# Rebalancing the hi/lo split fields per group, the engine that makes the low parts, and the sync queue's waits before each chunk load

A Trainium2 kernel in raw Bass, reviewed for correctness before it was run.

## The reference

~~~python
import numpy as np
import jax
import jax.numpy as jnp
def _softmax(x, axis=-1):
    return jax.nn.softmax(x, axis=axis)
def _gelu(x):
    return jax.nn.gelu(x, approximate=True)
def _silu(x):
    return jax.nn.silu(x)
def _sigmoid(x):
    return jax.nn.sigmoid(x)
def _layernorm(x, axis=-1, eps=1e-05):
    m = jnp.mean(x, axis=axis, keepdims=True)
    v = jnp.var(x, axis=axis, keepdims=True)
    return (x - m) / jnp.sqrt(v + eps)
def _scatter_add(tgt, idx, src, axis=0):
    return tgt.at[idx].add(src)
def _segment_sum(src, seg, n):
    return jax.ops.segment_sum(src, seg, n)
kernel_name = 'mk_dlrm_tower_d1_rec_r8_524a89'
def setup_inputs(seed: int=0):
    np.random.seed(seed)
    _w = jnp.asarray
    def _rec_inputs():
        import jax
        import jax.numpy as jnp
        _tk = jax.random.key(seed)
        dense_ctx = jax.random.normal(jax.random.fold_in(_tk, 190), (512, 16), jnp.float32)
        ids = jnp.stack([jax.random.randint(jax.random.fold_in(_tk, 200 + f), (512,), 0, v, jnp.int32) for f, v in enumerate([1250, 1250, 125000, 1250, 1250, 125000, 125000, 12500, 125000, 1000, 1000, 125000, 1000, 1250, 1000, 12500, 1250, 125000, 1000, 12500, 12500, 12500, 1000, 12500, 12500, 1000, 12500, 1000, 125000, 1000, 1000, 1250, 1000, 1250, 12500, 1250, 1250, 1000, 12500])], axis=1)
        tbl_0 = 0.05 * jax.random.normal(jax.random.fold_in(_tk, 500 + 0), (1250, 16), jnp.float32)
        tbl_1 = 0.05 * jax.random.normal(jax.random.fold_in(_tk, 500 + 1), (1250, 16), jnp.float32)
        tbl_2 = 0.05 * jax.random.normal(jax.random.fold_in(_tk, 500 + 2), (125000, 16), jnp.float32)
        tbl_3 = 0.05 * jax.random.normal(jax.random.fold_in(_tk, 500 + 3), (1250, 16), jnp.float32)
        tbl_4 = 0.05 * jax.random.normal(jax.random.fold_in(_tk, 500 + 4), (1250, 16), jnp.float32)
        tbl_5 = 0.05 * jax.random.normal(jax.random.fold_in(_tk, 500 + 5), (125000, 16), jnp.float32)
        tbl_6 = 0.05 * jax.random.normal(jax.random.fold_in(_tk, 500 + 6), (125000, 16), jnp.float32)
        tbl_7 = 0.05 * jax.random.normal(jax.random.fold_in(_tk, 500 + 7), (12500, 16), jnp.float32)
        tbl_8 = 0.05 * jax.random.normal(jax.random.fold_in(_tk, 500 + 8), (125000, 16), jnp.float32)
        tbl_9 = 0.05 * jax.random.normal(jax.random.fold_in(_tk, 500 + 9), (1000, 16), jnp.float32)
        tbl_10 = 0.05 * jax.random.normal(jax.random.fold_in(_tk, 500 + 10), (1000, 16), jnp.float32)
        tbl_11 = 0.05 * jax.random.normal(jax.random.fold_in(_tk, 500 + 11), (125000, 16), jnp.float32)
        tbl_12 = 0.05 * jax.random.normal(jax.random.fold_in(_tk, 500 + 12), (1000, 16), jnp.float32)
        tbl_13 = 0.05 * jax.random.normal(jax.random.fold_in(_tk, 500 + 13), (1250, 16), jnp.float32)
        tbl_14 = 0.05 * jax.random.normal(jax.random.fold_in(_tk, 500 + 14), (1000, 16), jnp.float32)
        tbl_15 = 0.05 * jax.random.normal(jax.random.fold_in(_tk, 500 + 15), (12500, 16), jnp.float32)
        tbl_16 = 0.05 * jax.random.normal(jax.random.fold_in(_tk, 500 + 16), (1250, 16), jnp.float32)
        tbl_17 = 0.05 * jax.random.normal(jax.random.fold_in(_tk, 500 + 17), (125000, 16), jnp.float32)
        tbl_18 = 0.05 * jax.random.normal(jax.random.fold_in(_tk, 500 + 18), (1000, 16), jnp.float32)
        tbl_19 = 0.05 * jax.random.normal(jax.random.fold_in(_tk, 500 + 19), (12500, 16), jnp.float32)
        tbl_20 = 0.05 * jax.random.normal(jax.random.fold_in(_tk, 500 + 20), (12500, 16), jnp.float32)
        tbl_21 = 0.05 * jax.random.normal(jax.random.fold_in(_tk, 500 + 21), (12500, 16), jnp.float32)
        tbl_22 = 0.05 * jax.random.normal(jax.random.fold_in(_tk, 500 + 22), (1000, 16), jnp.float32)
        tbl_23 = 0.05 * jax.random.normal(jax.random.fold_in(_tk, 500 + 23), (12500, 16), jnp.float32)
        tbl_24 = 0.05 * jax.random.normal(jax.random.fold_in(_tk, 500 + 24), (12500, 16), jnp.float32)
        tbl_25 = 0.05 * jax.random.normal(jax.random.fold_in(_tk, 500 + 25), (1000, 16), jnp.float32)
        tbl_26 = 0.05 * jax.random.normal(jax.random.fold_in(_tk, 500 + 26), (12500, 16), jnp.float32)
        tbl_27 = 0.05 * jax.random.normal(jax.random.fold_in(_tk, 500 + 27), (1000, 16), jnp.float32)
        tbl_28 = 0.05 * jax.random.normal(jax.random.fold_in(_tk, 500 + 28), (125000, 16), jnp.float32)
        tbl_29 = 0.05 * jax.random.normal(jax.random.fold_in(_tk, 500 + 29), (1000, 16), jnp.float32)
        tbl_30 = 0.05 * jax.random.normal(jax.random.fold_in(_tk, 500 + 30), (1000, 16), jnp.float32)
        tbl_31 = 0.05 * jax.random.normal(jax.random.fold_in(_tk, 500 + 31), (1250, 16), jnp.float32)
        tbl_32 = 0.05 * jax.random.normal(jax.random.fold_in(_tk, 500 + 32), (1000, 16), jnp.float32)
        tbl_33 = 0.05 * jax.random.normal(jax.random.fold_in(_tk, 500 + 33), (1250, 16), jnp.float32)
        tbl_34 = 0.05 * jax.random.normal(jax.random.fold_in(_tk, 500 + 34), (12500, 16), jnp.float32)
        tbl_35 = 0.05 * jax.random.normal(jax.random.fold_in(_tk, 500 + 35), (1250, 16), jnp.float32)
        tbl_36 = 0.05 * jax.random.normal(jax.random.fold_in(_tk, 500 + 36), (1250, 16), jnp.float32)
        tbl_37 = 0.05 * jax.random.normal(jax.random.fold_in(_tk, 500 + 37), (1000, 16), jnp.float32)
        tbl_38 = 0.05 * jax.random.normal(jax.random.fold_in(_tk, 500 + 38), (12500, 16), jnp.float32)
        _rk = jax.random.fold_in(_tk, 7)
        W_top1 = 0.05 * jax.random.normal(jax.random.fold_in(_tk, 801), (400, 512), jnp.float32)
        W_top2 = 0.0441942 * jax.random.normal(jax.random.fold_in(_tk, 802), (512, 256), jnp.float32)
        W_top3 = 0.0625 * jax.random.normal(jax.random.fold_in(_tk, 803), (256, 1), jnp.float32)
        b_top1 = jnp.zeros((512,), jnp.float32)
        b_top2 = jnp.zeros((256,), jnp.float32)
        return (dense_ctx, ids, tbl_0, tbl_1, tbl_2, tbl_3, tbl_4, tbl_5, tbl_6, tbl_7, tbl_8, tbl_9, tbl_10, tbl_11, tbl_12, tbl_13, tbl_14, tbl_15, tbl_16, tbl_17, tbl_18, tbl_19, tbl_20, tbl_21, tbl_22, tbl_23, tbl_24, tbl_25, tbl_26, tbl_27, tbl_28, tbl_29, tbl_30, tbl_31, tbl_32, tbl_33, tbl_34, tbl_35, tbl_36, tbl_37, tbl_38, W_top1, b_top1, W_top2, b_top2, W_top3)
    dense_ctx, ids, tbl_0, tbl_1, tbl_2, tbl_3, tbl_4, tbl_5, tbl_6, tbl_7, tbl_8, tbl_9, tbl_10, tbl_11, tbl_12, tbl_13, tbl_14, tbl_15, tbl_16, tbl_17, tbl_18, tbl_19, tbl_20, tbl_21, tbl_22, tbl_23, tbl_24, tbl_25, tbl_26, tbl_27, tbl_28, tbl_29, tbl_30, tbl_31, tbl_32, tbl_33, tbl_34, tbl_35, tbl_36, tbl_37, tbl_38, W_top1, b_top1, W_top2, b_top2, W_top3 = _rec_inputs()
    def _L0_rec_setup():
        import jax, jax.numpy as jnp
        import numpy as np
        M_FIELDS = 39
        EMB_D = 16
        UNITS = [128, 128, 128]
        BATCH = 256
        def _cin_forward(x, ws, bs):
            b, m, D = x.shape
            prev = x
            logit = []
            for k in range(len(ws)):
                h = prev.shape[1]
                z = jnp.einsum('bmd,bhd->bdmh', x, prev).reshape(b, D, m * h)
                t = jnp.einsum('bdc,co->bdo', z, ws[k]) + bs[k]
                t = jnp.transpose(t, (0, 2, 1))
                norm = jnp.sqrt(jnp.sum(t * t, axis=(-2, -1), keepdims=True))
                t = t / norm
                logit.append(t)
                prev = t
            return jnp.sum(jnp.concatenate(logit, axis=1), axis=-1)
        key = jax.random.key(seed)
        ks = jax.random.split(key, 4)
        x = jax.random.normal(ks[0], (BATCH, M_FIELDS, EMB_D), dtype=jnp.float32)
        w0 = jax.random.normal(ks[1], (M_FIELDS * M_FIELDS, UNITS[0]), dtype=jnp.float32) * 0.05
        w1 = jax.random.normal(ks[2], (UNITS[0] * M_FIELDS, UNITS[1]), dtype=jnp.float32) * 0.05
        w2 = jax.random.normal(ks[3], (UNITS[1] * M_FIELDS, UNITS[2]), dtype=jnp.float32) * 0.05
        b0 = jnp.zeros((UNITS[0],), dtype=jnp.float32)
        b1 = jnp.zeros((UNITS[1],), dtype=jnp.float32)
        b2 = jnp.zeros((UNITS[2],), dtype=jnp.float32)
        return {'x': x, 'w0': w0, 'w1': w1, 'w2': w2, 'b0': b0, 'b1': b1, 'b2': b2}
    _L0_rec_all = _L0_rec_setup()
    _L0_rec_in = {k: v for k, v in _L0_rec_all.items() if k in ('w0', 'w1', 'w2', 'b0', 'b1', 'b2')}
    del _L0_rec_all
    return {'dense_ctx': dense_ctx, 'ids': ids, 'tbl_0': tbl_0, 'tbl_1': tbl_1, 'tbl_2': tbl_2, 'tbl_3': tbl_3, 'tbl_4': tbl_4, 'tbl_5': tbl_5, 'tbl_6': tbl_6, 'tbl_7': tbl_7, 'tbl_8': tbl_8, 'tbl_9': tbl_9, 'tbl_10': tbl_10, 'tbl_11': tbl_11, 'tbl_12': tbl_12, 'tbl_13': tbl_13, 'tbl_14': tbl_14, 'tbl_15': tbl_15, 'tbl_16': tbl_16, 'tbl_17': tbl_17, 'tbl_18': tbl_18, 'tbl_19': tbl_19, 'tbl_20': tbl_20, 'tbl_21': tbl_21, 'tbl_22': tbl_22, 'tbl_23': tbl_23, 'tbl_24': tbl_24, 'tbl_25': tbl_25, 'tbl_26': tbl_26, 'tbl_27': tbl_27, 'tbl_28': tbl_28, 'tbl_29': tbl_29, 'tbl_30': tbl_30, 'tbl_31': tbl_31, 'tbl_32': tbl_32, 'tbl_33': tbl_33, 'tbl_34': tbl_34, 'tbl_35': tbl_35, 'tbl_36': tbl_36, 'tbl_37': tbl_37, 'tbl_38': tbl_38, 'W_top1': W_top1, 'b_top1': b_top1, 'W_top2': W_top2, 'b_top2': b_top2, 'W_top3': W_top3, 'L0_rec_w0': _L0_rec_in['w0'], 'L0_rec_w1': _L0_rec_in['w1'], 'L0_rec_w2': _L0_rec_in['w2'], 'L0_rec_b0': _L0_rec_in['b0'], 'L0_rec_b1': _L0_rec_in['b1'], 'L0_rec_b2': _L0_rec_in['b2']}
def reference(dense_ctx, ids, tbl_0, tbl_1, tbl_2, tbl_3, tbl_4, tbl_5, tbl_6, tbl_7, tbl_8, tbl_9, tbl_10, tbl_11, tbl_12, tbl_13, tbl_14, tbl_15, tbl_16, tbl_17, tbl_18, tbl_19, tbl_20, tbl_21, tbl_22, tbl_23, tbl_24, tbl_25, tbl_26, tbl_27, tbl_28, tbl_29, tbl_30, tbl_31, tbl_32, tbl_33, tbl_34, tbl_35, tbl_36, tbl_37, tbl_38, W_top1, b_top1, W_top2, b_top2, W_top3, L0_rec_w0, L0_rec_w1, L0_rec_w2, L0_rec_b0, L0_rec_b1, L0_rec_b2):
    import jax
    import jax.numpy as jnp
    def _L0_rec_ref(x, w0, w1, w2, b0, b1, b2):
        import jax, jax.numpy as jnp
        import numpy as np
        M_FIELDS = 39
        EMB_D = 16
        UNITS = [128, 128, 128]
        BATCH = 256
        def _cin_forward(x, ws, bs):
            b, m, D = x.shape
            prev = x
            logit = []
            for k in range(len(ws)):
                h = prev.shape[1]
                z = jnp.einsum('bmd,bhd->bdmh', x, prev).reshape(b, D, m * h)
                t = jnp.einsum('bdc,co->bdo', z, ws[k]) + bs[k]
                t = jnp.transpose(t, (0, 2, 1))
                norm = jnp.sqrt(jnp.sum(t * t, axis=(-2, -1), keepdims=True))
                t = t / norm
                logit.append(t)
                prev = t
            return jnp.sum(jnp.concatenate(logit, axis=1), axis=-1)
        return _cin_forward(x, [w0, w1, w2], [b0, b1, b2])
    e = jnp.stack([tbl_0[ids[:, 0]], tbl_1[ids[:, 1]], tbl_2[ids[:, 2]], tbl_3[ids[:, 3]], tbl_4[ids[:, 4]], tbl_5[ids[:, 5]], tbl_6[ids[:, 6]], tbl_7[ids[:, 7]], tbl_8[ids[:, 8]], tbl_9[ids[:, 9]], tbl_10[ids[:, 10]], tbl_11[ids[:, 11]], tbl_12[ids[:, 12]], tbl_13[ids[:, 13]], tbl_14[ids[:, 14]], tbl_15[ids[:, 15]], tbl_16[ids[:, 16]], tbl_17[ids[:, 17]], tbl_18[ids[:, 18]], tbl_19[ids[:, 19]], tbl_20[ids[:, 20]], tbl_21[ids[:, 21]], tbl_22[ids[:, 22]], tbl_23[ids[:, 23]], tbl_24[ids[:, 24]], tbl_25[ids[:, 25]], tbl_26[ids[:, 26]], tbl_27[ids[:, 27]], tbl_28[ids[:, 28]], tbl_29[ids[:, 29]], tbl_30[ids[:, 30]], tbl_31[ids[:, 31]], tbl_32[ids[:, 32]], tbl_33[ids[:, 33]], tbl_34[ids[:, 34]], tbl_35[ids[:, 35]], tbl_36[ids[:, 36]], tbl_37[ids[:, 37]], tbl_38[ids[:, 38]]], axis=1)
    z = _L0_rec_ref(e, L0_rec_w0, L0_rec_w1, L0_rec_w2, L0_rec_b0, L0_rec_b1, L0_rec_b2)
    z = z.reshape(z.shape[0], -1)
    h = jnp.concatenate([z, dense_ctx], axis=1)
    h = jnp.maximum(h @ W_top1 + b_top1, 0.0)
    h = jnp.maximum(h @ W_top2 + b_top2, 0.0)
    y = h @ W_top3
    return y
_drawn_inputs = setup_inputs
def setup_inputs(seed=0):
    import zlib
    import numpy as np
    out = dict(_drawn_inputs(seed))
    spreads = {'b_top1': (0.0, 0.1),
     'b_top2': (0.0, 0.1),
     'L0_rec_b0': (0.0, 0.1),
     'L0_rec_b1': (0.0, 0.1),
     'L0_rec_b2': (0.0, 0.1)}
    factors = {'tbl_0': 8.0,
     'tbl_1': 8.0,
     'tbl_2': 8.0,
     'tbl_3': 8.0,
     'tbl_4': 8.0,
     'tbl_5': 8.0,
     'tbl_6': 8.0,
     'tbl_7': 8.0,
     'tbl_8': 8.0,
     'tbl_9': 8.0,
     'tbl_10': 8.0,
     'tbl_11': 8.0,
     'tbl_12': 8.0,
     'tbl_13': 8.0,
     'tbl_14': 8.0,
     'tbl_15': 8.0,
     'tbl_16': 8.0,
     'tbl_17': 8.0,
     'tbl_18': 8.0,
     'tbl_19': 8.0,
     'tbl_20': 8.0,
     'tbl_21': 8.0,
     'tbl_22': 8.0,
     'tbl_23': 8.0,
     'tbl_24': 8.0,
     'tbl_25': 8.0,
     'tbl_26': 8.0,
     'tbl_27': 8.0,
     'tbl_28': 8.0,
     'tbl_29': 8.0,
     'tbl_30': 8.0,
     'tbl_31': 8.0,
     'tbl_32': 8.0,
     'tbl_33': 8.0,
     'tbl_34': 8.0,
     'tbl_35': 8.0,
     'tbl_36': 8.0,
     'tbl_37': 8.0,
     'tbl_38': 8.0,
     'L0_rec_w0': 5.954,
     'L0_rec_w1': 8.0,
     'L0_rec_w2': 8.0}
    for name, (base, spread) in spreads.items():
        noise = np.random.default_rng([zlib.crc32(name.encode()), seed]).standard_normal(out[name].shape)
        drawn = base * np.exp(spread * noise) if base else spread * noise
        out[name] = jnp.asarray(drawn.astype(out[name].dtype))
    for name, factor in factors.items():
        out[name] = (out[name] * factor).astype(out[name].dtype)
    return out
~~~

## The kernel before

This version passed the check below.

~~~python
import concourse.bass as bass
import numpy as np
from concourse import mybir
from contextlib import ExitStack
FIELDS = 39
EMB = 16
BATCH = 512
UNITS = 128
TOP1, TOP2 = 512, 256
CB = 32
CHUNKS = BATCH // CB
ROWS = CB * EMB
GATHERS = 10
SLOT_FIELDS = 128 // CB
LAST_SLOTS = FIELDS * CB - (GATHERS - 1) * 128
OFFSETS = (FIELDS + 1) // 2
PER_TILE = 128 // FIELDS
PAIR_TILES = -(-OFFSETS // PER_TILE)
PAIR_ROWS = PER_TILE * FIELDS
LAST_PAIR_ROWS = (OFFSETS - PER_TILE * (PAIR_TILES - 1)) * FIELDS
PAIR_OFFSETS = list(range(1, OFFSETS)) + [0]
GROUP = 3
CIN_GROUPS = [list(range(g, g + GROUP)) for g in range(0, FIELDS, GROUP)]
PAIR_GROUPS = [[0, 1], [2, 3], [4, 5], [6]]
NG, NP = len(CIN_GROUPS), len(PAIR_GROUPS)
ORDER = [(1, i) for i in range(8)] + [(0, 0)] + [(1, i) for i in range(8, NG)] + \
        [(0, i) for i in range(1, NP)] + [(2, i) for i in range(NG)]
LAST_ORDER = [(k, i) for k, i in ORDER if k]
PER_BODY = len(ORDER)
ROT_PLACE = [0, 2, 0, 4]
ROT_TILES = 5
RING = 5
SPLITS_IN_GROUP = [2, 1, 2, 2, 1, 2, 2, 1, 2, 2, 1, 2, 0]
SPLIT_FIELDS = [GROUP * (g + 1) - 1 - n for g in range(NG) for n in reversed(range(SPLITS_IN_GROUP[g]))]
WHOLE_FIELDS = [m for m in range(FIELDS) if m not in SPLIT_FIELDS]
WEIGHT_ORDER = SPLIT_FIELDS + WHOLE_FIELDS
SPLIT = len(SPLIT_FIELDS)
SPLIT_SLOTS = 4
DMA_SCRATCH = 8192
SPLIT_SEQ = [(k, n) for k in (1, 2) for n in range(SPLIT)]
LOW_ON_VECTOR = [n % 5 == 4 for n in range(SPLIT)]
STAGE_TILES = -(-SPLIT * UNITS // ROWS)
assert len(SPLIT_SEQ) % SPLIT_SLOTS == 0
assert PER_BODY % RING == 0 and FIELDS % GROUP == 0
SCRATCH_FIELDS = FIELDS + 5 * SLOT_FIELDS
def cin_kernel(nc, idx_in, base_in, table, ctx_t, w0a, w0b, w1, w2, b0, b1, b2,
               w_top1, b_top1, w_top2, b_top2, w_top3, out):
    f32, f32r, i32 = mybir.dt.float32, mybir.dt.float32r, mybir.dt.int32
    ALU, ACT, AX = mybir.AluOpType, mybir.ActivationFunctionType, mybir.AxisListType
    F32_MAX = float(np.finfo(np.float32).max)
    scratch = nc.dram_tensor("x_scratch", [CHUNKS, SCRATCH_FIELDS * CB, EMB], f32, kind="Internal").ap()
    with ExitStack() as ctx:
        def sb(name, shape, dt=f32):
            return ctx.enter_context(nc.sbuf_tensor(name, shape, dt))
        def pb(name):
            return ctx.enter_context(nc.psum_tensor(name, [128, 512], f32))
        def sem(name):
            return ctx.enter_context(nc.semaphore(name))
        ids_sb = sb("ids_sb", [128, CHUNKS * GATHERS], i32)
        base_sb = sb("base_sb", [128, GATHERS], i32)
        idx = sb("idx", [128, 2, GATHERS], i32)
        gathered = sb("gathered", [128, 2, GATHERS, EMB])
        x_rep = sb("x_rep", [128, ROWS])
        x_rot = sb("x_rot", [128, ROT_TILES, ROWS])
        x_all = sb("x_all", [128, FIELDS, ROWS])
        z = sb("z", [128, RING, GROUP, ROWS])
        h0 = sb("h0", [128, 3 * BATCH])
        ssq = sb("ssq", [128, 3, CB])
        dsum = sb("dsum", [128, 3, CB])
        root = sb("root", [128, 3, CB])
        r = sb("r", [128, 3, CB])
        ra = sb("ra", [128, 3, CB])
        rb = sb("rb", [128, 3, CB])
        rc = sb("rc", [128, 3, CB])
        ones = sb("ones", [128, 128])
        w0_sb = sb("w0_sb", [128, PAIR_TILES, UNITS])
        w_sb = {k: sb(f"w{k}_sb", [128, len(WHOLE_FIELDS), UNITS]) for k in (1, 2)}
        w_hi = {k: sb(f"w{k}_hi", [128, SPLIT, UNITS], f32r) for k in (1, 2)}
        w_lo = {k: sb(f"w{k}_lo", [128, SPLIT, UNITS], f32r) for k in (1, 2)}
        z_hi = sb("z_hi", [128, SPLIT_SLOTS, ROWS], f32r)
        z_lo = sb("z_lo", [128, SPLIT_SLOTS, ROWS], f32r)
        bias = sb("bias", [128, 3])
        top3_sb = sb("top3_sb", [128, TOP2 // 128])
        btop1_sb = sb("btop1_sb", [128, TOP1 // 128])
        btop2_sb = sb("btop2_sb", [128, TOP2 // 128])
        z_tiles = z[:, :, :, :].rearrange("p s j n -> p (s j) n")
        w0b_sb = z_tiles[:, RING * GROUP - 2:RING * GROUP, :].rearrange("p a (b o) -> p (a b) o", o=UNITS)
        w_raw = {k: x_all[:, FIELDS - k * STAGE_TILES:FIELDS - (k - 1) * STAGE_TILES, :]
                 .rearrange("p a (b o) -> p (a b) o", o=UNITS)[:, 0:SPLIT, :] for k in (1, 2)}
        h1 = x_all[:, 0:TOP1 // 128, :]
        h2 = x_all[:, TOP1 // 128:TOP1 // 128 + TOP2 // 128, :]
        y_sb = x_all[0:1, 6, :]
        top1_sb = x_all[:, 7:10, :]
        top1c_sb = x_all[0:EMB, 10, :]
        ctx_sb = x_all[0:EMB, 11, :]
        top2_sb = x_all[:, 12:14, :].rearrange("p a (b n) -> p (a b) n", n=TOP2)
        acc = [pb("acc0"), pb("acc1"), pb("acc2")]
        norm2 = pb("norm2")
        top_ps = [pb(f"top{n}") for n in range(TOP1 // 128)]
        u = [top_ps[0], top_ps[1], norm2]
        t = [top_ps[2][:, :], top_ps[3][:, :], norm2[:, :]]
        ids_loaded = sem("ids_loaded")
        idx_made = sem("idx_made")
        gather_done = sem("gather_done")
        scratch_written = sem("scratch_written")
        pairs_loaded = [sem(f"pairs_loaded{p}") for p in range(NP)]
        fields_loaded = [sem(f"fields_loaded{g}") for g in range(NG)]
        w0_loaded = sem("w0_loaded")
        w0_folded = sem("w0_folded")
        bias_loaded = sem("bias_loaded")
        w_loaded = {1: sem("w1_loaded"), 2: sem("w2_loaded")}
        top_loaded = sem("top_loaded")
        top_bias_loaded = sem("top_bias_loaded")
        w_split_loaded = {k: sem(f"w{k}_split_loaded") for k in (1, 2)}
        w_hi_made = sem("w_hi_made")
        w_lo_made = sem("w_lo_made")
        hi_ready = sem("hi_ready")
        lo_ready_pool = sem("lo_ready_pool")
        lo_ready_vector = sem("lo_ready_vector")
        ones_made = sem("ones_made")
        z_ready = sem("z_ready")
        z_used = sem("z_used")
        scaled = [None, sem("scaled1"), sem("scaled2")]
        biased = [sem(f"biased{k}") for k in range(3)]
        squared = [sem(f"squared{k}") for k in range(3)]
        values_summed = sem("values_summed")
        summed = [sem(f"summed{k}") for k in range(3)]
        norm_done = sem("norm_done")
        root_done = sem("root_done")
        r_step = sem("r_step")
        h_ready = sem("h_ready")
        h1_ps = sem("h1_ps")
        h1_done = sem("h1_done")
        h2_ps = sem("h2_ps")
        h2_done = sem("h2_done")
        y_ps = sem("y_ps")
        y_done = sem("y_done")
        y_stored = sem("y_stored")
        PARTS = [slice(0, BATCH - CB), slice(BATCH - CB, BATCH)]
        PAIR_LOADS = [sum(PER_TILE * g[0] + kk < OFFSETS for kk in range(PER_TILE)) + (PER_TILE if g[0] == 0 else 0)
                      for g in PAIR_GROUPS]
        R_STEPS = 4
        def group_no(body, i):
            return body * PER_BODY + (NP + i)
        def order_of(body):
            return LAST_ORDER if isinstance(body, int) and body == CHUNKS - 1 else ORDER
        def group_at(body, k, i):
            return order_of(body).index((k, i))
        def groups_through(k, chunk):
            if k == 0:
                return NP if isinstance(chunk, int) and chunk == 0 else \
                    group_no(chunk - 1, group_at(0, 0, NP - 1) + 1)
            return group_no(chunk, group_at(chunk, k, (NG if k else NP) - 1) + 1)
        def splits_of(i):
            return [n for n, m in enumerate(SPLIT_FIELDS) if m // GROUP == i]
        def part_slot(k, n):
            return ((k - 1) * SPLIT + n) % SPLIT_SLOTS
        def split_slot_free(c, k, n):
            before = (k - 1) * SPLIT + n - SPLIT_SLOTS
            if before < 0:
                if isinstance(c, int) and c == 0:
                    return None
                c = c - 1
            k, n = SPLIT_SEQ[before]
            return group_no(c, group_at(c, k, SPLIT_FIELDS[n] // GROUP)) + 1
        def low_no(c, k, n):
            same = [m for m in range(SPLIT) if LOW_ON_VECTOR[m] == LOW_ON_VECTOR[n]]
            return c * (2 * len(same)) + (k - 1) * len(same) + same.index(n)
        def split_no(c, k, n):
            return c * (2 * SPLIT) + (k - 1) * SPLIT + n
        def low_part(eng, engine, c, k, n, done):
            m = SPLIT_FIELDS[n]
            slot = (NP + group_at(c, k, m // GROUP)) % RING
            eng.wait_ge(hi_ready, split_no(c, k, n) + 1)
            engine.tensor_tensor(out=z_lo[:, part_slot(k, n), :], in0=z[:, slot, m % GROUP, :],
                                 in1=z_hi[:, part_slot(k, n), :].bitcast(f32), op=ALU.subtract).then_inc(done, 1)
        def values_through(c):
            return (c + 1) * 3 + (0 if isinstance(c, int) and c == CHUNKS - 1 else 1)
        def over_bodies(eng, body):
            body(0, True, False)
            with eng.Fori(1, CHUNKS - 1) as c:
                body(c, False, False)
            body(CHUNKS - 1, False, True)
        block = ctx.enter_context(nc.Block())
        @block.gpsimd
        def _(pool):
            nc.gpsimd.memset(ones[:, :], 1.0).then_inc(ones_made, 1)
            def make_rows(c, parity):
                nc.gpsimd.tensor_tensor(out=idx[:, parity, :], in0=ids_sb[:, bass.ds(c * GATHERS, GATHERS)],
                                        in1=base_sb[:, :], op=ALU.add).then_inc(idx_made, 1)
            def start_chunk(c, parity, last=False):
                if not (isinstance(c, int) and c < 1):
                    pool.wait_ge(gather_done, c * (16 * GATHERS))
                if not (isinstance(c, int) and c < 2):
                    pool.wait_ge(scratch_written, (c - 1) * 48)
                pool.wait_ge(idx_made, c + 1)
                if not last:
                    make_rows(c + 1, 1 - parity)
            def gather(parity, j):
                n = 128 if j < GATHERS - 1 else LAST_SLOTS
                nc.gpsimd.indirect_dma_start(
                    out=gathered[0:n, parity, j, :], out_offset=None, in_=table[:, :],
                    in_offset=bass.IndirectOffsetOnAxis(ap=idx[0:n, parity, j:j + 1], axis=0)
                ).then_inc(gather_done, 16)
            def body(c, parity, more=True, last=False):
                if more:
                    start_chunk(c + 2, parity, last)
                lows = [(k, n) for k, n in SPLIT_SEQ if not LOW_ON_VECTOR[n]]
                every = len(lows) // GATHERS
                for at, (k, n) in enumerate(lows):
                    low_part(pool, nc.gpsimd, c, k, n, lo_ready_pool)
                    if more and at % every == 0 and at // every < GATHERS:
                        gather(parity, at // every)
            pool.wait_ge(ids_loaded, 32)
            make_rows(0, 0)
            for c in range(2):
                start_chunk(c, c)
                for j in range(GATHERS):
                    gather(c, j)
            body(0, 0)
            with pool.Fori(1, CHUNKS - 4, 2) as c:
                body(c, 1)
                body(c + 1, 0)
            body(CHUNKS - 3, 1, True, True)
            body(CHUNKS - 2, 0, False)
            body(CHUNKS - 1, 1, False)
        @block.sync
        def _(sp):
            def store_chunk(c, parity):
                g = gathered[:, parity, :, :]
                dst = scratch[bass.ds(c, 1), :, :].rearrange("c n e -> (c n) e")
                full = (GATHERS - 1) * 128
                sp.dma_start(dst[0:full, :].rearrange("(j p) e -> p j e", p=128),
                             g[:, 0:GATHERS - 1, :]).then_inc(scratch_written, 16)
                sp.dma_start(dst[full:full + LAST_SLOTS, :].rearrange("(j p) e -> p j e", p=LAST_SLOTS),
                             g[0:LAST_SLOTS, GATHERS - 1:GATHERS, :]).then_inc(scratch_written, 16)
                sp.dma_start(dst[FIELDS * CB:SCRATCH_FIELDS * CB, :].rearrange("(j p) e -> p j e", p=128),
                             g[:, 0:5, :]).then_inc(scratch_written, 16)
            def chunk_rows(c):
                return scratch[bass.ds(c, 1), :, :].rearrange("c (m b) e -> (c m) (b e)", b=CB)
            def load_pairs(c, p):
                rows = chunk_rows(c)
                tiles = PAIR_GROUPS[p]
                for kk in range(PER_TILE):
                    at = slice(kk * FIELDS, (kk + 1) * FIELDS)
                    if p == 0:
                        sp.dma_start(x_rep[at, :], rows[0:FIELDS, :]).then_inc(pairs_loaded[p], 16)
                    offsets = [PAIR_OFFSETS[PER_TILE * t + kk] for t in tiles if PER_TILE * t + kk < OFFSETS]
                    if offsets:
                        first = rows[offsets[0]:offsets[0] + FIELDS, :]
                        window = bass.AP(first.tensor, first.offset,
                                         [[ROWS, FIELDS], [PER_TILE * ROWS, len(offsets)], [1, ROWS]])
                        sp.dma_start(x_rot[at, ROT_PLACE[p]:ROT_PLACE[p] + len(offsets), :],
                                     window).then_inc(pairs_loaded[p], 16)
            def load_fields(c, g):
                rows = chunk_rows(c)[g * GROUP:(g + 1) * GROUP, :].rearrange("m n -> (m n)")
                sp.dma_start(x_all[:, g * GROUP:(g + 1) * GROUP, :].rearrange("p m n -> p (m n)"),
                             rows.partition_broadcast(128)).then_inc(fields_loaded[g], 16)
            sp.dma_start(ids_sb[:, :], idx_in).then_inc(ids_loaded, 16)
            sp.dma_start(base_sb[:, :], base_in).then_inc(ids_loaded, 16)
            sp.wait_ge(gather_done, 16 * GATHERS)
            store_chunk(0, 0)
            sp.wait_ge(scratch_written, 48)
            for p in (0, 1, 3):
                load_pairs(0, p)
            sp.wait_ge(z_ready, 1)
            load_pairs(0, 2)
            for g in range(NG):
                if g == (FIELDS - 2 * STAGE_TILES) // GROUP:
                    sp.wait_ge(w_lo_made, 2)
                load_fields(0, g)
            sp.wait_ge(gather_done, 2 * 16 * GATHERS)
            store_chunk(1, 1)
            def next_chunk(c, more, parity=0):
                sp.wait_ge(scratch_written, (c + 2) * 48)
                sp.wait_ge(z_ready, groups_through(0, c))
                for p in (0, 1, 3):
                    load_pairs(c + 1, p)
                sp.wait_ge(z_ready, group_no(c, group_at(c, 0, 0) + 1))
                load_pairs(c + 1, 2)
                for g in range(NG):
                    sp.wait_ge(z_ready, group_no(c, group_at(c, 2, g) + 1))
                    load_fields(c + 1, g)
                if more:
                    sp.wait_ge(gather_done, (c + 3) * (16 * GATHERS))
                    store_chunk(c + 2, parity)
            next_chunk(0, True)
            with sp.Fori(1, CHUNKS - 3, 2) as c:
                next_chunk(c, True, 1)
                next_chunk(c + 1, True, 0)
            next_chunk(CHUNKS - 3, True, 1)
            next_chunk(CHUNKS - 2, False)
            sp.wait_ge(z_ready, group_no(CHUNKS - 1, group_at(CHUNKS - 1, 2, 4) + 1))
            sp.dma_start(top1_sb, w_top1[0:3 * 128, :].rearrange("(k p) n -> p k n", p=128)).then_inc(top_loaded, 16)
            sp.dma_start(top1c_sb, w_top1[3 * 128:3 * 128 + EMB, :]).then_inc(top_loaded, 16)
            sp.dma_start(ctx_sb, ctx_t).then_inc(top_loaded, 16)
            sp.dma_start(top2_sb, w_top2.rearrange("(k p) n -> p k n", p=128)).then_inc(top_loaded, 16)
            sp.wait_ge(y_done, 1)
            sp.dma_start(out, y_sb[:, :]).then_inc(y_stored, 16)
            sp.wait_ge(y_stored, 16)
        @block.scalar
        def _(act):
            act.dma_start(w0_sb[0:PAIR_ROWS, :, :], w0a).then_inc(w0_loaded, 16)
            act.dma_start(w0b_sb[0:PAIR_ROWS, 0:PAIR_TILES, :], w0b).then_inc(w0_loaded, 16)
            for k, b in enumerate((b0, b1, b2)):
                act.dma_start(bias[:, k:k + 1], b).then_inc(bias_loaded, 16)
            for k, w in ((1, w1), (2, w2)):
                act.dma_start(w_raw[k], w[:, 0:SPLIT, :]).then_inc(w_split_loaded[k], 16)
            act.dma_start(w_sb[1][:, :, :], w1[:, SPLIT:FIELDS, :]).then_inc(w_loaded[1], 16)
            for k in (1, 2):
                act.wait_ge(w_split_loaded[k], 16)
                nc.scalar.activation(w_hi[k][:, :, :], w_raw[k], ACT.Copy).then_inc(w_hi_made, 1)
            act.wait_ge(pairs_loaded[1], PAIR_LOADS[1] * 16)
            act.dma_start(w_sb[2][:, :, :], w2[:, SPLIT:FIELDS, :]).then_inc(w_loaded[2], 16)
            act.dma_start(top3_sb[:, :], w_top3).then_inc(top_bias_loaded, 16)
            act.dma_start(btop1_sb[:, :], b_top1).then_inc(top_bias_loaded, 16)
            act.dma_start(btop2_sb[:, :], b_top2).then_inc(top_bias_loaded, 16)
            act.wait_ge(bias_loaded, 48)
            def layer_sums(k):
                return acc[0][:, :] if k == 0 else u[k][:, :]
            def add_bias(k, c):
                if k == 0:
                    act.wait_ge(z_used, groups_through(0, c))
                else:
                    act.wait_ge(scaled[k], c + 1)
                nc.scalar.activation(t[k], layer_sums(k), ACT.Identity, bias=bias[:, k:k + 1]).then_inc(biased[k], 1)
            def square(k, c):
                if k == 0 and not (isinstance(c, int) and c == 0):
                    act.wait_ge(summed[0], c)
                if k == 2:
                    act.wait_ge(values_summed, values_through(c))
                    nc.scalar.activation(u[2][:, :], t[2], ACT.Square).then_inc(squared[2], 1)
                else:
                    nc.scalar.activation(u[k][:, :], layer_sums(k), ACT.Square,
                                         bias=bias[:, k:k + 1]).then_inc(squared[k], 1)
            def finish(k, c):
                add_bias(k, c)
                square(k, c)
            def roots(n, ks):
                act.wait_ge(norm_done, n + 1)
                if not (isinstance(n, int) and n == 0):
                    act.wait_ge(r_step, n * R_STEPS)
                nc.scalar.activation(root[:, ks[0]:ks[-1] + 1, :],
                                     norm2[:, ks[0] * CB:(ks[-1] + 1) * CB].rearrange("p (k b) -> p k b", b=CB),
                                     ACT.Sqrt).then_inc(root_done, 1)
            def highs(c, k, i):
                for n in splits_of(i):
                    free = split_slot_free(c, k, n)
                    if free is not None:
                        act.wait_ge(z_used, free)
                    act.wait_ge(z_ready, group_no(c, group_at(c, k, i)) + 1)
                    slot = (NP + group_at(c, k, i)) % RING
                    nc.scalar.activation(z_hi[:, part_slot(k, n), :], z[:, slot, SPLIT_FIELDS[n] % GROUP, :],
                                         ACT.Copy).then_inc(hi_ready, 1)
            def body(c, first, last):
                for i in range(NG):
                    highs(c, 1, i)
                    if i == 3 and not first:
                        add_bias(2, c - 1)
                    if i == 4 and not first:
                        square(2, c - 1)
                finish(1, c)
                for i in range(NG):
                    highs(c, 2, i)
                    if i == 1 and not last:
                        finish(0, c + 1)
                    if i == 8:
                        roots(c + 1, [k for k in range(3) if not (k == 0 and last) and not (k == 2 and first)])
            finish(0, 0)
            roots(0, [0])
            over_bodies(act, body)
            finish(2, CHUNKS - 1)
            roots(CHUNKS + 1, [2])
            act.wait_ge(top_bias_loaded, 3 * 16)
            def relu1(part):
                for n in range(TOP1 // 128):
                    act.wait_ge(h1_ps, part * (TOP1 // 128) + n + 1)
                    nc.scalar.activation(h1[:, n, PARTS[part]], top_ps[n][:, PARTS[part]], ACT.Relu,
                                         bias=btop1_sb[:, n:n + 1]).then_inc(h1_done, 1)
            def relu2(part):
                for n in range(TOP2 // 128):
                    act.wait_ge(h2_ps, part * (TOP2 // 128) + n + 1)
                    nc.scalar.activation(h2[:, n, PARTS[part]], acc[n][:, PARTS[part]], ACT.Relu,
                                         bias=btop2_sb[:, n:n + 1]).then_inc(h2_done, 1)
            relu1(0)
            relu1(1)
            relu2(0)
            relu2(1)
            act.wait_ge(y_ps, 1)
            nc.scalar.copy(y_sb[:, :], acc[2][0:1, :]).then_inc(y_done, 1)
        @block.tensor
        def _(pe):
            def use_group(c, i, k, tiles, chunk):
                g = group_no(c, i)
                slot = (NP + i) % RING
                total = PAIR_TILES if k == 0 else FIELDS
                if tiles[0] == 0 and not (isinstance(chunk, int) and chunk == 0):
                    pe.wait_ge(squared[0] if k == 0 else scaled[k], chunk)
                pe.wait_ge(z_ready, g + 1)
                splits = splits_of(tiles[0] // GROUP) if k else []
                for j, tile in enumerate(tiles[:len(tiles) - len(splits)]):
                    rows = 128 if k else (LAST_PAIR_ROWS if tile == PAIR_TILES - 1 else PAIR_ROWS)
                    w = w_sb[k][:, WHOLE_FIELDS.index(tile), :] if k else w0_sb[0:rows, tile, :]
                    mm = nc.tensor.matmul(acc[k][:, :], w, z[0:rows, slot, j, :],
                                          start=(tile == 0), stop=(tile == total - 1))
                for n in splits:
                    pe.wait_ge(lo_ready_vector if LOW_ON_VECTOR[n] else lo_ready_pool, low_no(c, k, n) + 1)
                    for w, x in ((w_lo, z_hi), (w_hi, z_hi), (w_hi, z_lo)):
                        mm = nc.tensor.matmul(acc[k][:, :], w[k][:, n, :], x[:, part_slot(k, n), :],
                                              start=False, stop=(x is z_lo and SPLIT_FIELDS[n] == FIELDS - 1))
                mm.then_inc(z_used, 1)
            def norms(n, ks, chunks):
                for k, ch in zip(ks, chunks):
                    pe.wait_ge(summed[k], ch + 1)
                if not (isinstance(n, int) and n == 0):
                    pe.wait_ge(r_step, n * R_STEPS)
                nc.tensor.matmul(norm2[:, ks[0] * CB:(ks[-1] + 1) * CB], ones[:, :],
                                 ssq[:, ks[0]:ks[-1] + 1, :].rearrange("p k b -> p (k b)"),
                                 start=True, stop=True).then_inc(norm_done, 1)
            def body(c, first, last):
                if first:
                    pe.wait_ge(w_loaded[1], 16)
                    pe.wait_ge(w_lo_made, 1)
                for at, (k, i) in enumerate(order_of(c)):
                    if first and (k, i) == (2, 0):
                        pe.wait_ge(w_loaded[2], 16)
                        pe.wait_ge(w_lo_made, 2)
                    use_group(c, at, k, (CIN_GROUPS if k else PAIR_GROUPS)[i], c if k else c + 1)
                    if (k, i) == (2, 5):
                        ks = [k for k in range(3) if not (k == 0 and last) and not (k == 2 and first)]
                        norms(c + 1, ks, [c + 1 - k for k in ks])
            pe.wait_ge(w0_folded, 2)
            pe.wait_ge(ones_made, 1)
            for i, tiles in enumerate(PAIR_GROUPS):
                use_group(0, i - NP, 0, tiles, 0)
            norms(0, [0], [0])
            over_bodies(pe, body)
            pe.wait_ge(top_loaded, 4 * 16)
            pe.wait_ge(top_bias_loaded, 3 * 16)
            N1, N2 = TOP1 // 128, TOP2 // 128
            feats = [(top1c_sb, ctx_sb)] + \
                    [(top1_sb[:, k, :], h0[:, k * BATCH:(k + 1) * BATCH]) for k in range(3)]
            def top1(part, k):
                w, x = feats[k]
                for n in range(N1):
                    if part and k == 0:
                        pe.wait_ge(h1_done, n + 1)
                    mm = nc.tensor.matmul(top_ps[n][:, PARTS[part]], w[:, n * 128:(n + 1) * 128],
                                          x[:, PARTS[part]], start=(k == 0), stop=(k == 3))
                    if k == 3:
                        mm.then_inc(h1_ps, 1)
            def top2(part):
                for k in range(N1):
                    pe.wait_ge(h1_done, part * N1 + k + 1)
                    if part and k == 0:
                        pe.wait_ge(h2_done, N2)
                    for n in range(N2):
                        mm = nc.tensor.matmul(acc[n][:, PARTS[part]], top2_sb[:, k, n * 128:(n + 1) * 128],
                                              h1[:, k, PARTS[part]], start=(k == 0), stop=(k == N1 - 1))
                        if k == N1 - 1:
                            mm.then_inc(h2_ps, 1)
            def top3(part):
                for k in range(N2):
                    pe.wait_ge(h2_done, part * N2 + k + 1)
                    mm = nc.tensor.matmul(acc[2][0:1, PARTS[part]], top3_sb[:, k:k + 1], h2[:, k, PARTS[part]],
                                          start=(k == 0), stop=(k == N2 - 1))
                return mm
            pe.wait_ge(h_ready, CHUNKS + 1)
            for k in range(2):
                top1(0, k)
            norms(CHUNKS + 1, [2], [CHUNKS - 1])
            for k in range(2, 4):
                top1(0, k)
            pe.wait_ge(h_ready, CHUNKS + 2)
            for k in range(4):
                top1(1, k)
            top2(0)
            top2(1)
            top3(0)
            top3(1).then_inc(y_ps, 1)
        @block.vector
        def _(dve):
            def make_group(c, i, k, tiles, chunk):
                g = group_no(c, i)
                slot = (NP + i) % RING
                n = len(tiles)
                if not (isinstance(g, int) and g < RING):
                    dve.wait_ge(z_used, g + 1 - RING)
                if k == 0:
                    p = PAIR_GROUPS.index(tiles)
                    dve.wait_ge(pairs_loaded[p], (chunk + 1) * (PAIR_LOADS[p] * 16))
                    rows = LAST_PAIR_ROWS if tiles[-1] == PAIR_TILES - 1 else PAIR_ROWS
                    a = x_rep[0:rows, :]
                    b = x_rot[0:rows, ROT_PLACE[p]:ROT_PLACE[p] + n, :]
                else:
                    if k == 1:
                        dve.wait_ge(fields_loaded[tiles[0] // GROUP], (chunk + 1) * 16)
                    if tiles[0] == 0:
                        dve.wait_ge(biased[k - 1], chunk + 1)
                    rows = 128
                    a = t[k - 1]
                    b = x_all[:, tiles[0]:tiles[0] + n, :]
                nc.vector.tensor_tensor(out=z[0:rows, slot, 0:n, :], in0=a.unsqueeze(1).to_broadcast([rows, n, ROWS]),
                                        in1=b, op=ALU.mult).then_inc(z_ready, 1)
            def weights_low(k):
                dve.wait_ge(w_hi_made, k)
                nc.vector.tensor_tensor(out=w_lo[k][:, :, :], in0=w_raw[k], in1=w_hi[k][:, :, :].bitcast(f32),
                                        op=ALU.subtract).then_inc(w_lo_made, 1)
            def lows(c, k, i):
                for n in splits_of(i):
                    if LOW_ON_VECTOR[n]:
                        low_part(dve, nc.vector, c, k, n, lo_ready_vector)
            def scale(k, c, n):
                dve.wait_ge(z_used, groups_through(k, c))
                dve.wait_ge(r_step, n * R_STEPS)
                nc.vector.tensor_tensor(
                    out=u[k][:, :].rearrange("p (b e) -> p b e", e=EMB),
                    in0=acc[k][:, :].rearrange("p (b e) -> p b e", e=EMB),
                    in1=r[:, k - 1, :].unsqueeze(2).to_broadcast([128, CB, EMB]), op=ALU.mult).then_inc(scaled[k], 1)
            def sum_values(k, c):
                dve.wait_ge(biased[k], c + 1)
                nc.vector.tensor_reduce(dsum[:, k, :], t[k].rearrange("p (b e) -> p b e", e=EMB),
                                        AX.X, ALU.add).then_inc(values_summed, 1)
            def sum_squares(k, c):
                dve.wait_ge(squared[k], c + 1)
                nc.vector.tensor_reduce(ssq[:, k, :], u[k][:, :].rearrange("p (b e) -> p b e", e=EMB),
                                        AX.X, ALU.add).then_inc(summed[k], 1)
            def reciprocals(n, ks):
                s = slice(ks[0], ks[-1] + 1)
                sq = norm2[:, ks[0] * CB:(ks[-1] + 1) * CB].rearrange("p (k b) -> p k b", b=CB)
                dve.wait_ge(root_done, n + 1)
                nc.vector.reciprocal(ra[:, s, :], root[:, s, :]).then_inc(r_step, 1)
                dve.wait_ge(r_step, n * R_STEPS + 1)
                nc.vector.scalar_tensor_tensor(out=rb[:, s, :], in0=sq, scalar=F32_MAX, in1=ra[:, s, :],
                                               op0=ALU.min, op1=ALU.mult).then_inc(r_step, 1)
                dve.wait_ge(r_step, n * R_STEPS + 2)
                nc.vector.scalar_tensor_tensor(out=rc[:, s, :], in0=rb[:, s, :], scalar=-0.5, in1=ra[:, s, :],
                                               op0=ALU.mult, op1=ALU.mult).then_inc(r_step, 1)
                dve.wait_ge(r_step, n * R_STEPS + 3)
                nc.vector.scalar_tensor_tensor(out=r[:, s, :], in0=rc[:, s, :], scalar=1.5, in1=ra[:, s, :],
                                               op0=ALU.add, op1=ALU.mult).then_inc(r_step, 1)
                dve.wait_ge(r_step, n * R_STEPS + 4)
                k0 = ks[0]
                feats = h0[:, bass.ds(n * CB + k0 * (BATCH - CB), (len(ks) - 1) * (BATCH - CB) + CB)]
                feats = bass.AP(feats.tensor, feats.offset, [feats.ap[0], [BATCH - CB, len(ks)], [1, CB]])
                nc.vector.tensor_tensor(out=feats, in0=r[:, s, :], in1=dsum[:, s, :], op=ALU.mult).then_inc(h_ready, 1)
            def body(c, first, last):
                ks = [k for k in range(3) if not (k == 0 and last) and not (k == 2 and first)]
                for at, (k, i) in enumerate(order_of(c)):
                    if (k, i) == (2, 0):
                        scale(1, c, c + 1)
                    make_group(c, at, k, (CIN_GROUPS if k else PAIR_GROUPS)[i], c if k else c + 1)
                    if k:
                        lows(c, k, i - 1)
                        if i == NG - 1:
                            lows(c, k, i)
                    if (k, i) == (1, 3) and not first:
                        scale(2, c - 1, c + 1)
                    if (k, i) == (1, 4) and not first:
                        sum_values(2, c - 1)
                    if (k, i) == (1, 6) and not first:
                        sum_squares(2, c - 1)
                    if (k, i) == (2, 1):
                        sum_values(1, c)
                        sum_squares(1, c)
                    if (k, i) == (2, 3) and not last:
                        sum_values(0, c + 1)
                        sum_squares(0, c + 1)
                    if (k, i) == (2, 10):
                        reciprocals(c + 1, ks)
            dve.wait_ge(w0_loaded, 32)
            full = slice(0, PAIR_TILES - 1)
            nc.vector.tensor_tensor(out=w0_sb[0:PAIR_ROWS, full, :], in0=w0_sb[0:PAIR_ROWS, full, :],
                                    in1=w0b_sb[0:PAIR_ROWS, full, :], op=ALU.add).then_inc(w0_folded, 1)
            nc.vector.tensor_tensor(out=w0_sb[0:FIELDS, PAIR_TILES - 1, :], in0=w0_sb[0:FIELDS, PAIR_TILES - 1, :],
                                    in1=w0b_sb[0:FIELDS, PAIR_TILES - 1, :], op=ALU.add).then_inc(w0_folded, 1)
            dve.wait_ge(w0_folded, 2)
            weights_low(1)
            weights_low(2)
            for i, tiles in enumerate(PAIR_GROUPS):
                make_group(0, i - NP, 0, tiles, 0)
            sum_values(0, 0)
            sum_squares(0, 0)
            reciprocals(0, [0])
            over_bodies(dve, body)
            scale(2, CHUNKS - 1, CHUNKS + 1)
            sum_values(2, CHUNKS - 1)
            sum_squares(2, CHUNKS - 1)
            reciprocals(CHUNKS + 1, [2])
def kernel(**inputs):
    import concourse.bacc as bacc
    from concourse.bass_utils import run_bass_kernel_spmd
    def lay(a):
        return np.ascontiguousarray(a)
    tables = [np.asarray(inputs[f"tbl_{f}"]) for f in range(FIELDS)]
    starts = np.concatenate([[0], np.cumsum([a.shape[0] for a in tables])])[:FIELDS].astype(np.int32)
    slot_fields = GATHERS * SLOT_FIELDS
    def slots(a):
        a = a.reshape(CHUNKS, CB, FIELDS).transpose(0, 2, 1)
        a = np.concatenate([a, np.zeros((CHUNKS, slot_fields - FIELDS, CB), a.dtype)], axis=1)
        a = a.reshape(CHUNKS, GATHERS, SLOT_FIELDS * CB)
        return lay(a.transpose(2, 0, 1).reshape(128, CHUNKS * GATHERS))
    order_a = np.zeros((PAIR_ROWS, PAIR_TILES), np.int64)
    order_b = np.zeros((PAIR_ROWS, PAIR_TILES), np.int64)
    for n, k in enumerate(PAIR_OFFSETS):
        for i in range(FIELDS):
            j = (i + k) % FIELDS
            at = (n % PER_TILE * FIELDS + i, n // PER_TILE)
            order_a[at], order_b[at] = i * FIELDS + j, j * FIELDS + i
    w0 = np.asarray(inputs["L0_rec_w0"])
    def fields_first(w):
        return lay(w.reshape(FIELDS, UNITS, UNITS).transpose(1, 0, 2)[:, WEIGHT_ORDER, :])
    arrays = {
        "ids": slots(np.asarray(inputs["ids"])),
        "bases": lay(slots(np.broadcast_to(starts, (BATCH, FIELDS)))[:, 0:GATHERS]),
        "table": lay(np.concatenate(tables, axis=0)),
        "ctx_t": lay(np.asarray(inputs["dense_ctx"]).T),
        "w0a": lay(w0[order_a]),
        "w0b": lay(w0[order_b]),
        "w1": fields_first(np.asarray(inputs["L0_rec_w1"])),
        "w2": fields_first(np.asarray(inputs["L0_rec_w2"])),
        "b0": lay(np.asarray(inputs["L0_rec_b0"]).reshape(UNITS, 1)),
        "b1": lay(np.asarray(inputs["L0_rec_b1"]).reshape(UNITS, 1)),
        "b2": lay(np.asarray(inputs["L0_rec_b2"]).reshape(UNITS, 1)),
        "w_top1": lay(inputs["W_top1"]),
        "b_top1": lay(np.asarray(inputs["b_top1"]).reshape(TOP1 // 128, 128).T),
        "w_top2": lay(inputs["W_top2"]),
        "b_top2": lay(np.asarray(inputs["b_top2"]).reshape(TOP2 // 128, 128).T),
        "w_top3": lay(np.asarray(inputs["W_top3"]).reshape(TOP2 // 128, 128).T),
    }
    nc = bacc.Bacc("TRN2", target_bir_lowering=False, num_devices=1, dynamic_dma_scratch_size=DMA_SCRATCH)
    args = [nc.dram_tensor(f"in_{name}", a.shape, mybir.dt.from_np(a.dtype), kind="ExternalInput").ap()
            for name, a in arrays.items()]
    args.append(nc.dram_tensor("scores", (1, BATCH), mybir.dt.float32, kind="ExternalOutput").ap())
    cin_kernel(nc, *args)
    got = run_bass_kernel_spmd(nc, [{f"in_{name}": a for name, a in arrays.items()}], core_ids=[0])
    return got.results[0]["scores"].reshape(BATCH, 1)
~~~

## The change

The change moves more of the layer 1 and 2 contraction onto the three-product f32r path: 24 of 39 fields are split instead of 20, two in every group except the last. The low parts are redistributed so that Vector makes every fourth one and GpSimd makes the rest. Staging, weight tiles and semaphore targets all follow from the derived constants. On the sync queue, the wait for the scratch store now stands after the wait for the pair groups, with its target written as `c * 48 + 96`.

~~~diff
--- before.py
+++ after.py
@@ -29,17 +29,17 @@
 PER_BODY = len(ORDER)
 ROT_PLACE = [0, 2, 0, 4]
 ROT_TILES = 5
 RING = 5
-SPLITS_IN_GROUP = [2, 1, 2, 2, 1, 2, 2, 1, 2, 2, 1, 2, 0]
+SPLITS_IN_GROUP = [2, 2, 2, 2, 2, 2, 2, 2, 2, 2, 2, 2, 0]
 SPLIT_FIELDS = [GROUP * (g + 1) - 1 - n for g in range(NG) for n in reversed(range(SPLITS_IN_GROUP[g]))]
 WHOLE_FIELDS = [m for m in range(FIELDS) if m not in SPLIT_FIELDS]
 WEIGHT_ORDER = SPLIT_FIELDS + WHOLE_FIELDS
 SPLIT = len(SPLIT_FIELDS)
 SPLIT_SLOTS = 4
 DMA_SCRATCH = 8192
 SPLIT_SEQ = [(k, n) for k in (1, 2) for n in range(SPLIT)]
-LOW_ON_VECTOR = [n % 5 == 4 for n in range(SPLIT)]
+LOW_ON_VECTOR = [n % 4 == 3 for n in range(SPLIT)]
 STAGE_TILES = -(-SPLIT * UNITS // ROWS)
 assert len(SPLIT_SEQ) % SPLIT_SLOTS == 0
 assert PER_BODY % RING == 0 and FIELDS % GROUP == 0
 SCRATCH_FIELDS = FIELDS + 5 * SLOT_FIELDS
@@ -271,10 +271,10 @@
                 load_fields(0, g)
             sp.wait_ge(gather_done, 2 * 16 * GATHERS)
             store_chunk(1, 1)
             def next_chunk(c, more, parity=0):
-                sp.wait_ge(scratch_written, (c + 2) * 48)
                 sp.wait_ge(z_ready, groups_through(0, c))
+                sp.wait_ge(scratch_written, c * 48 + 96)
                 for p in (0, 1, 3):
                     load_pairs(c + 1, p)
                 sp.wait_ge(z_ready, group_no(c, group_at(c, 0, 0) + 1))
                 load_pairs(c + 1, 2)
~~~

## The check

The check is the build for the chip, then a run in the instruction-level simulator with its race detector on. The run must end, and the outputs must be finite and agree with the reference within bounds. The ways it can end:

A. it passes
B. a data race: two accesses to the same memory (SBUF, PSUM or DRAM) that nothing orders, a PSUM bank conflict among them
C. a semaphore race: a wait that different increments can meet, or an increment or clear that is not ordered with a wait and can change what the wait sees
D. deadlock or hang: instructions wait on each other for ever, whether the build finds the cycle, the simulator stops, or the run times out
E. NaN or inf turns up in an output or on the way
F. wrong values: finite, but they differ from the reference by more than the check allows
G. a read of memory that was never written or still holds another tile's data, or an access out of bounds
H. the build refuses the kernel: no space, an operand or instruction that the hardware rules do not allow, or a check of the builder such as low-precision accumulation
I. the chip stops the program with an error

## The review, before the run

**SBUF space.** `SPLIT` goes from 20 to 24.
- `w_hi` and `w_lo` become 24·512 B each per layer, 49152 B together. `w_sb` falls to 15·512·2 = 15360 B. The net growth is 4096 B per partition.
- The large tensors are `x_all` 79872, `z` 30720, `x_rot` 10240, `z_hi`+`z_lo` 16384 and `h0` 6144. All tensors with small padding come to about 218.9 KB.
- The Trainium skill's page "SBUF — State Buffer" gives 224 KiB active per partition, less the DMA scratch. With `DMA_SCRATCH = 8192` that leaves 221184 B.
- It fits with roughly 2.2 KB spare. This is the tightest number in the change.

**Staging in `x_all`.** `STAGE_TILES` is 24·128/512 = 6.
- `w_raw[1]` covers tiles 33–38 and `w_raw[2]` covers 27–32. Each gives exactly 24 blocks, so `[0:SPLIT]` is in range.
- The guard `g == (FIELDS - 2 * STAGE_TILES) // GROUP` gives 27//3 = 9. Group 9 starts at field 27, the first staged tile, and group 8 ends at 26.
- `sp.wait_ge(w_lo_made, 2)` follows both ACT copies through `w_hi_made`, so no staged byte is overwritten early.
- Vector makes both low weights before its first group, so SP's wait closes no cycle.

**Field partition and accumulation flags.** Split fields are 3g+1 and 3g+2 for g < 12. Whole fields are 3g plus 36, 37, 38, which makes 15.
- Tile 0 is whole and is issued first, so `start=(tile == 0)` still opens the group. Tile 38 is whole and closes it.
- `WEIGHT_ORDER` and `w1[:, SPLIT:FIELDS, :]` agree with `WHOLE_FIELDS.index(tile)`.

**`z_hi`/`z_lo` slots.** `SPLIT_SEQ` has 48 entries and 48 % 4 = 0, so slots line up across chunks.
- ACT's wait on `split_slot_free` points four splits back, which within a layer is now always two groups of that layer back. Chunk start wraps to (2,20)–(2,23) of `c - 1`.
- PE waits for each low before its three products, so `z_used` covers ACT's read, the low's read and PE's reads.
- The writer of `z_lo` waits on `hi_ready`, which follows ACT's slot wait. Slot 3 is always Vector's and slots 0–2 are always GpSimd's.

**`z` ring.** `make_group` waits for `g + 1 - RING`. Every group's last matmul comes after its low waits, so no GpSimd or ACT read is left when Vector overwrites the slot.

**Counts.** `hi_ready` advances 48 per chunk, `lo_ready_pool` 36 and `lo_ready_vector` 12. `split_no` and `low_no` derive the same strides, and each semaphore has one engine incrementing it in order.

**Gathers.** `lows` has 36 entries and `every` = 3, so gathers go out at 0, 3, …, 27. That is all ten, matching the 160 increments per chunk.

**Deadlock.**
- Vector's lows now fall in odd groups, each after the next group of its layer is made.
- `lows(c,1,3)` needs split 7, for which ACT waits on PE's use of (1,1). That needs Vector's split 3, done after `make_group` for (1,2).
- ACT's `add_bias(2, c-1)` at i = 3 needs `scale(2)`, which Vector issues before it asks for split 7.
- `lows(c,2,9)` waits for ACT beyond `roots` at i = 8. That needs the norm after (2,5), whose sums are issued by (2,3).
- Split 23 is made after (k,12), before `scale(1)` waits for (1,12). Each wait points backwards.

**Moved sync wait.** `c * 48 + 96` equals `(c + 2) * 48`.
- No instruction stood between the two waits, and both still precede `load_pairs`, so the DRAM read of chunk c+1 follows its three stores.
- Later stores are issued only after the wait, so increments of two chunks cannot mix at it.
- `z_ready` at `groups_through(0, c)` is reached in the preceding body, so going first cannot block.

**PSUM.** Banks and ordering of `norm2`, `t` and `u` are unchanged. `values_through` and `R_STEPS` do not depend on `SPLIT`.

**Numerics.** Four more fields drop the lo·lo term. The 20 earlier ones passed with the same scheme, so a 20% larger share should stay within bounds.

Least trust: the SBUF margin, should the builder reserve more than counted here.

A 90%, B 2%, C 1%, D 2%, E 0.3%, F 1.5%, G 0.5%, H 2.5%, I 0.2%.

Forecast: A.

## The result

The version passed the check.

## An earlier try

An earlier version of this change deadlocked:

~~~text
DeadlockException: Deadlock detected!
simulate(): machine quiescent with 21 timeline(s) still parked — deadlock:
  core 0 I-1510: parked on SemWait { wait: SyncWait { sync_type: semaphore, id: 138, ant_name: Some("scaled1"), wait_mode: sem_ge_imm, wait_value: Some(1), wait_reg: None }, receive_overhead_ns: 8 }
  core 0 I-1511: parked on DeviceAcquire { device: Engine { engine: Activation, component: WAIT_STAGE }, role: OTHER, parts: DeviceParts { mask: 65535, mode: 0 } }
  core 0 I-1513: parked on DeviceAcquire { device: Engine { engine: Activation, component: WAIT_STAGE }, role: OTHER, parts: DeviceParts { mask: 65535, mode: 0 } }
  core 0 I-179: parked on SemWait { wait: SyncWait { sync_type: semaphore, id: 132, ant_name: Some("hi_ready"), wait_mode: sem_ge_imm, wait_value: Some(25), wait_reg: None }, receive_overhead_ns: 35 }
  core 0 I-181: parked on DeviceAcquire { device: Engine { engine: Pool, component: WAIT_STAGE }, role: OTHER, parts: DeviceParts { mask: 65535, mode: 0 } }
  core 0 I-2165: parked on DeviceAcquire { device: Engine { engine: PE, component: WAIT_STAGE }, role: OTHER, parts: DeviceParts { mask: 65535, mode: 0 } }
[cut]
~~~

From that version to this one:

~~~diff
--- before.py
+++ after.py
@@ -238,10 +238,10 @@
                              g[:, 0:5, :]).then_inc(scratch_written, 16)
             def chunk_rows(c):
                 return scratch[bass.ds(c, 1), :, :].rearrange("c (m b) e -> (c m) (b e)", b=CB)
-            def load_pairs(c, p, parts=range(PER_TILE)):
+            def load_pairs(c, p):
                 rows = chunk_rows(c)
                 tiles = PAIR_GROUPS[p]
-                for kk in parts:
+                for kk in range(PER_TILE):
                     at = slice(kk * FIELDS, (kk + 1) * FIELDS)
                     if p == 0:
                         sp.dma_start(x_rep[at, :], rows[0:FIELDS, :]).then_inc(pairs_loaded[p], 16)
@@ -273,20 +273,17 @@
             store_chunk(1, 1)
             def next_chunk(c, more, parity=0):
                 sp.wait_ge(z_ready, groups_through(0, c))
+                sp.wait_ge(scratch_written, c * 48 + 96)
                 for p in (0, 1, 3):
                     load_pairs(c + 1, p)
+                sp.wait_ge(z_ready, group_no(c, group_at(c, 0, 0) + 1))
+                load_pairs(c + 1, 2)
+                for g in range(NG):
+                    sp.wait_ge(z_ready, group_no(c, group_at(c, 2, g) + 1))
+                    load_fields(c + 1, g)
                 if more:
                     sp.wait_ge(gather_done, (c + 3) * (16 * GATHERS))
                     store_chunk(c + 2, parity)
-                sp.wait_ge(z_ready, group_no(c, group_at(c, 0, 0) + 1))
-                load_pairs(c + 1, 2, [0])
-                if more:
-                    sp.wait_ge(scratch_written, (c + 3) * 48)
-                load_pairs(c + 1, 2, [1, 2])
-                for g in range(NG):
-                    sp.wait_ge(z_ready, group_no(c, group_at(c, 2, g) + 1))
-                    load_fields(c + 1, g)
-            sp.wait_ge(scratch_written, 2 * 48)
             next_chunk(0, True)
             with sp.Fori(1, CHUNKS - 3, 2) as c:
                 next_chunk(c, True, 1)
~~~

## Which parts matter

Each of these was run through the same check:

- the change without its part at lines 33 to 33 (from `SPLITS_IN_GROUP = [2, 1, 2, 2, 1, 2, 2, 1, 2, 2, 1, 2, 0]`) of the kernel before: passed the check
- the change without its part at lines 41 to 41 (from `LOW_ON_VECTOR = [n % 5 == 4 for n in range(SPLIT)]`) of the kernel before: passed the check
- the change without its part at lines 275 to 277 (from `sp.wait_ge(scratch_written, (c + 2) * 48)`) of the kernel before: passed the check

## Why

The version passed. Each of its three parts was also taken out singly, and all three runs passed. So no single part is needed to make the other two pass, and the pass has to rest on orderings that hold with or without each part.

**Sync queue.** `c * 48 + 96` equals `(c + 2) * 48`, and nothing stands between the two swapped waits. Both precede `load_pairs(c + 1, p)`. The run with the old order passed, so the swap does not decide the outcome.

What separates this version from the earlier try's deadlock is where the gather wait stands. In this version `sp.wait_ge(gather_done, (c + 3) * (16 * GATHERS))` is the last wait in `next_chunk`, after `load_pairs(c + 1, 2)` and every `load_fields`.

The earlier try put that wait and `store_chunk` before `load_pairs(c+1, 2, [0])`. For chunk 0 the cycle counts out as follows:
- SP stands at `gather_done` >= 480. The loads of pair group 2 for chunk 1 come later in its code.
- Vector's order has (0,2) before (2,0). `make_group` for (0,2) waits on `pairs_loaded[2]`, so `scale(1, 0, 1)` at (2,0) is not issued.
- ACT reaches `finish(1, 0)`, whose `add_bias` waits for `scaled1` >= 1. The layer 2 `highs` come after it.
- GpSimd has 18 layer 1 lows and issues gathers after lows 0, 3, …, 15, six in all. The low after those 18 is split 0 of layer 2, which waits for `split_no(0, 2, 0) + 1` = 25.
- Six gathers give 320 + 96 = 416, short of 480.

The printed dump shows ACT parked on `scaled1` at 1 and GpSimd parked on `hi_ready` at 25. The Vector and SP waits fall in the cut part, so those two links come from code order. The diff between the two versions touches only this queue.

**Lows and the `z` ring.** Vector makes split 3, 7, … one group of its layer late, so PE can wait in one group while Vector makes the next. With (0,0) between (1,7) and (1,8), the lag is two positions in `ORDER`. The ring wait `g + 1 - RING` looks five back, so it does not close a loop. A much longer lag could close one (not run).

**Split slots.** 48 entries modulo 4 is 0, so slots keep their places across chunks. From the fifth split of chunk 0 on, ACT waits on `split_slot_free` before it writes `z_hi`; the first four have no earlier use to wait for. `z_lo` is written only after `hi_ready`, which follows that wait. The run with the old `LOW_ON_VECTOR` let both engines write one slot in turn and still passed, so the order comes from the semaphores and not from fixed slot ownership.

**Accumulation.** Two splits in every group but the last, which has none, leave fields 0 and 38 whole, so `start=(tile == 0)` is still issued. A 3 in the first entry, with another entry changed so that the assert on `len(SPLIT_SEQ) % SPLIT_SLOTS` still holds, would make field 0 split, its products would carry `start=False`, and no matmul of layers 1 and 2 would carry `start=True` (not run).

**Space.** The tensors come to 218788 B per partition against 221184 B. The build accepted them. Each further split field adds 1024 B, so 28 would not fit by this count (not run).

**Not settled.** The runs do not give the size of the numeric error or its margin, nor whether the swap or the new split saves time.

## On a chip

The simulator pass does not show how a chip rounds the `f32r` copies in `w_hi` and `z_hi`, on which the three-product path rests; nothing shown settles that. The DRAM store and reload rest on full `scratch_written` counts, which the Trainium skill's page "DMA: Bandwidth & Descriptors" names as the point at which all data has landed.

## The review in hindsight

The forecast was right. The deciding steps were the dependency trace under **Deadlock** and the finding that the moved sync wait has the same target and nothing in between; the run with the old order agrees with the latter.

The trace has a harmless gap. It says, rightly, that `add_bias(2, c-1)` "needs `scale(2)`, which Vector issues before it asks for split 7". In ACT's `body`, `highs(c, 1, i)` stands before `add_bias` at i = 3, so split 7's high part does not depend on that step at all. The link left to close is split 11 in group 5. There ACT must first pass `square(2, c - 1)`, which waits on `values_summed`. Vector issues `sum_values(2, c - 1)` at (1,4), before `lows(c, 1, 5)` after (1,6), so that link holds too; the review never mentions it.

The review also counted the ten gathers without asking which layer's low each stands behind. Four of them sit behind layer 2 lows, and that makes the place of SP's gather wait critical, as the earlier try showed.

## What to carry to other kernels

When a queue's waits are reordered, check what the queue has still to issue below each wait, and whether the wait's producer needs any of it, directly or through other engines. In the earlier try, a wait for gathers interleaved with layer 2 work stood above loads needed to reach layer 2, and all engines stopped; with those loads first, the kernel passed. Swapping two adjacent waits that both precede the same work did not change the outcome of the check here.
